# A change to a kernel

A Trainium2 kernel in raw Bass. Each change is traced through the code before it is run; then its result is given, and at the end why.

## The inputs

From the reference program:

~~~python
kernel_name = 'mk_decoder_preln_d1_seqx_r4_4040d3'
~~~

The reference program's inputs, by name, type and shape:

~~~text
x: float32 [16, 128, 256]
ctx_1024: float32 [16, 128, 256]
L0_attn_w_q: float32 [256, 256]
L0_attn_w_k: float32 [256, 256]
L0_attn_w_v: float32 [256, 256]
L0_xattn_Wq: float32 [8, 128, 256]
L0_xattn_bq: float32 [8, 128]
L0_xattn_Wk: float32 [8, 128, 256]
L0_xattn_bk: float32 [8, 128]
L0_xattn_Wv: float32 [8, 128, 256]
L0_xattn_bv: float32 [8, 128]
L0_xattn_Wc: float32 [256, 1024]
L0_xattn_bc: float32 [256]
L0_ffn_rw1: float32 [256, 256]
L0_ffn_rb1: float32 [256]
L0_ffn_rw2: float32 [256, 8]
L0_ffn_rb2: float32 [8]
L0_ffn_ew1: float32 [8, 256, 512]
L0_ffn_eb1: float32 [8, 512]
L0_ffn_ew2: float32 [8, 512, 256]
L0_ffn_eb2: float32 [8, 256]
~~~

## The kernel

This version passes the check below. Parts that the changes do not touch are left out, as marked.

~~~python
from contextlib import ExitStack
import numpy as np
import concourse.bass as bass
from concourse import mybir
F32 = mybir.dt.float32
F16 = mybir.dt.float16
BF16 = mybir.dt.bfloat16
U32 = mybir.dt.uint32
ALU = mybir.AluOpType
ACT = mybir.ActivationFunctionType
AX = mybir.AxisListType.X
P = 128
B, L, D = 16, 128, 256
GB = 4
G = B // GB
TOK = GB * L
KC = D // P
H, DH = 8, 128
DILATIONS = (1, 1, 2, 2, 4, 4, 8, 8)
WIN = 64
E, HID = 8, 512
MC = HID // P
PARTS = E + E // 2
EPS = 1e-5
NEG = -1e30
UP = 256.0
DOWN = 1.0 / (UP * UP)
MID = 16.0
MID_DOWN = 1.0 / (MID * UP)
ATTN_SCALE = DOWN * DOWN / float(D) ** 0.5
ROW = 2 * D + 2 * E
def bc(ap, shape):
    return ap.to_broadcast(shape)
class Room:
    def __init__(self, ap):
        self.ap, self.at = ap, 0
    def take(self, a, b):
        view = self.ap[:, self.at:self.at + a * b].rearrange("p (a b) -> p a b", a=a)
        self.at += a * b
        assert self.at <= self.ap.shape[1]
        return view
def attention_phase(nc, shared, dram, debug_out=None):
# ... lines 43 to 48 left out
    with ExitStack() as ctx:
        def sb(name, shape, dt=F32):
            return ctx.enter_context(nc.sbuf_tensor(name, shape, dt))
        def bank(name):
            return ctx.enter_context(nc.psum_tensor(name, [P, 512], F32))
        def sem(name):
            return ctx.enter_context(nc.semaphore(name))
# ... lines 56 to 115 left out
        TPA, TPB, PJ, SC, OV, OP = 8, 7, 18, (8, 6), 2, 6
        PROJ = 14
        HALVES = (slice(0, GB // 2), slice(GB // 2, GB))
        LAST = ((("sc", SC[0] * G - 3), ("sc", SC[1] * G - 2)), (("pj", PJ * G), ("pj", PJ * G)))
# ... lines 120 to 170 left out
            def part(c):
                sp.dma_start(raw[c % 2][:], staged[:, c]).then_inc(raw_in[c % 2], 16)
            def keep_part(c):
                sp.wait_ge(part_lo, c + 1)
                sp.dma_start(split[:, c], halves[c % 2][:]).then_inc(halves_out[c % 2], 16)
                if c + 2 < PARTS:
                    part(c + 2)
            def context(g):
                sp.wait_ge(c_lo, g)
                sp.dma_start(cg[:], c_t[g]).then_inc(cg_in, 16)
            def tokens(g):
                sp.wait_ge(ov_free, OV * (g - 1) + 2)
                sp.wait_ge(op_free, OP * (g - 1) + 2)
                sp.dma_start(xg[:], x_t[g]).then_inc(xg_in, 16)
# ... lines 185 to 215 left out
        def _(pool):
# ... lines 217 to 219 left out
            def power(k, n, bs=slice(0, GB)):
                pool.wait_ge(ln[k]["var"], n + 1)
                pool.tensor_tensor(rstd[:, bs], veps[:, bs], nhalf[:, bs], ALU.pow).then_inc(ln[k]["pow"], 1)
            def front(g, r=None):
                for i, dst in enumerate((qr, kr)):
                    pool.wait_ge(pj_free[0], PJ * g + i + 1)
                    pool.wait_ge(pj_free[1], PJ * g + i + 1)
                    if r is not None:
                        pool.wait_ge(max1, g)
                    pool.tensor_tensor(dst[:, 0, :], rope[:, 0, :], rope[:, 2, :], ALU.add)
                    pool.tensor_tensor(dst[:, 1, :], rope[:, 3, :], rope[:, 1, :], ALU.subtract)\
                        .then_inc(rope_add, 1)
                    if i == 0 and r is not None:
                        power(3, r)
                power(2, g)
# ... lines 235 to 239 left out
            def back(g, more):
                for n in range(8):
                    if n == 0 and more:
                        power(1, g + 1)
                    if n >= 2:
                        pool.wait_ge((tpA_full, tpB_full)[n % 2],
                                     (TPA * g + 4, TPB * g + 3)[n % 2] + (n - 2) // 2 + 1)
                    pool.wait_ge(inv2_done, 8 * g + n + 1)
                    pool.tensor_tensor(pn2[:, n % 2], p2[:, n % 2],
                                       inv2[:, n % 2, :].unsqueeze(2).to_broadcast([P, 4, P]), ALU.mult)\
                        .then_inc(norm2, 1)
# ... lines 251 to 260 left out
        def _(act):
            copy = lambda out, in_, scale=1.0: act.activation(out, in_, ACT.Copy, scale=scale)
            def high(k, n, dst, bs=slice(0, GB)):
                act.wait_ge(ln[k]["xn"], n + 1)
                copy(dst, xn[:, bs]).then_inc(ln[k]["hi"], 1)
            def early(g, part):
                if part == 0:
                    act.wait_ge(cg_in, 16 * (g + 1))
                    copy(ch[:], cg[:], UP).then_inc(c_hi, 1)
                else:
                    act.wait_ge(tpA_full, TPA * (g - 1) + 4)
                    high(1, g, nh[:])
            def turned(g, part):
                act.wait_ge(tpA_full, TPA * g + 1 + part)
                copy((xTh, cTh)[part][:], tpA[:].bitcast(F16)).then_inc(tpA_free, 1)
# ... lines 276 to 288 left out
            def rows_high(r):
                act.wait_ge(row_out, 16 * r + 16)
                high(3, r, row[:, :, 0:D])
            def router(r, u0, u1):
                for m in range(KC):
                    act.wait_ge(sc_full[m], (u0, u1)[m] + 2)
                    act.activation(th[:, m, :], sc[m][:], ACT.Tanh, bias=rb1half[:, m:m + 1],
                                   scale=0.5 * DOWN).then_inc(r_tanh, 1)
            def gate_exp(r):
                act.wait_ge(gdiff, r + 1)
                act.activation(ge[:], gd[:], ACT.Exp).then_inc(gexp, 1)
            def part_high(r, k):
                c = k % 2
                act.wait_ge(raw_in[c], 32 * r + 16 * (k // 2) + 16)
                act.wait_ge(halves_out[c], 32 * r + 16 * (k // 2) + 16)
                copy(halves[c][:, :, 0, :], raw[c][:], UP).then_inc(part_hi, 1)
            def weights_high(i, q, src):
                act.wait_ge(q, 16)
                copy(w2h[:, :, 1024 * i:1024 * i + 1024], src, UP).then_inc(w2_hi, 1)
            def front(g, r=None):
                if r is not None:
                    part_high(r, 1)
                for i, (bank_, full, free, use) in enumerate(((ov, ov_full, ov_free, OV * g), (op, op_full, op_free, OP * g))):
# ... lines 312 to 315 left out
                project(g, 0, range(2))
                if r is not None:
                    part_high(r, 2)
                    rows_high(r)
# ... lines 320 to 329 left out
                copy(pT1[:], tpA[:]).then_inc(tpA_free, 1)
                if r is not None:
                    act.wait_ge(sc_full[0], SC[0] * r + 7)
                    copy(rTh[:], sc0[:].bitcast(F16)).then_inc(sc_free[0], 1)
                project(g, 1, range(1))
                if r is not None:
                    part_high(r, 3)
                project(g, 1, range(1, 4))
                if r is not None:
                    act.wait_ge(rope_add, 2 * g + 2)
                    router(r, SC[0] * r + 6, SC[1] * r + 4)
# ... lines 341 to 345 left out
                high(2, g, nh[:])
                project(g, 1, range(4 if r is not None else 6, 8))
                act.wait_ge(tpA_full, TPA * g + 4)
                copy(xTh[:], tpA[:].bitcast(F16)).then_inc(tpA_free, 1)
# ... lines 350 to 354 left out
            def up_high(i):
                act.wait_ge(up_in[i], 16)
                e = slice(E // 2 + 2 * i, E // 2 + 2 * i + 2)
                copy(up[:, e, :, 0, :].rearrange("p e m d -> p (e m) d"),
                     up_f[:, 2 * i:2 * i + 2, :].rearrange("p e (m d) -> p (e m) d", m=MC), UP).then_inc(up_hi, 1)
            def back(g, more):
                project(g, 2, range(5))
                for n in range(8 + 4):
                    if n >= 4:
# ... lines 364 to 368 left out
                        copy(oTh[:, (m // 2) % 2, hh:hh + 4, :].rearrange("p a b -> p (a b)"), pj[m % 2][:], MID)\
                            .then_inc(o_hi, 1)
                    if more and n == 8:
                        early(g + 1, 0)
                    if more and n == 11:
                        part_high(g, 0)
                        turned(g + 1, 0)
                    if not more and n in (4, 6):
                        up_high((4, 6).index(n))
                    if n >= 8:
# ... lines 379 to 387 left out
                    last.then_inc(sc_free[s], 1)
                    if more and n == 0:
                        early(g + 1, 1)
                if more:
# ... lines 392 to 406 left out
            def last_high(h):
                high(3, G - 1 + h, row[:, HALVES[h], 0:D], HALVES[h])
            def last_turned(h):
                act.wait_ge(tpA_full, TPA * G + h + 1)
                t = slice(h * 2 * P, (h + 1) * 2 * P)
                copy(rTh[:, :, t], tpA[:].bitcast(F16).rearrange("p (c t) -> p c t", c=KC)[:, :, t]).then_inc(tpA_free, 1)
            def last_hidden(h):
                for m in range(KC):
                    name, use = LAST[h][m]
                    act.wait_ge(banks[name][1][m], use + 1)
                    t = slice(h * 2 * P, (h + 1) * 2 * P)
                    act.activation(th[:, m, t], banks[name][0][m][:, 0:2 * P], ACT.Tanh, bias=rb1half[:, m:m + 1],
                                   scale=0.5 * DOWN).then_inc(last_tanh, 1)
# ... lines 420 to 428 left out
        def _(dve):
            def norm(k, n, src, bs=slice(0, GB)):
                for b in range(bs.start, bs.stop):
                    last = dve.bn_stats(stats[:, b, :], src[:, b, :])
                last.then_inc(ln[k]["stats"], 1)
                dve.wait_ge(ln[k]["stats"], n + 1)
                dve.sem_inc(waited, 1)
                for b in range(bs.start, bs.stop):
                    last = dve.bn_aggr(mv[:, b, :], stats[:, b, :])
                last.then_inc(ln[k]["aggr"], 1)
                dve.wait_ge(ln[k]["aggr"], n + 1)
                dve.tensor_scalar(veps[:, bs], mv[:, bs, 1], EPS, None, ALU.add).then_inc(ln[k]["var"], 1)
            def normed(k, n, src, bs=slice(0, GB)):
                dve.wait_ge(ln[k]["pow"], n + 1)
                dve.tensor_scalar(rstd_up[:, bs], rstd[:, bs], UP, None, ALU.mult).then_inc(ln[k]["rstd"], 1)
                dve.wait_ge(ln[k]["rstd"], n + 1)
                for b in range(bs.start, bs.stop):
                    last = dve.tensor_scalar(xn[:, b, :], src[:, b, :], mv[:, b, 0:1], rstd_up[:, b:b + 1],
                                             ALU.subtract, ALU.mult)
                last.then_inc(ln[k]["xn"], 1)
            def low(k, n, hi, dst, bs=slice(0, GB)):
                dve.wait_ge(ln[k]["xn"], n + 1)
                dve.wait_ge(ln[k]["hi"], n + 1)
                dve.tensor_tensor(dst, xn[:, bs], hi, ALU.subtract).then_inc(ln[k]["lo"], 1)
            def context_low(g):
                dve.wait_ge(c_hi, g + 1)
                dve.scalar_tensor_tensor(out=cl[:], in0=cg[:], scalar=UP, in1=ch[:], op0=ALU.mult,
                                         op1=ALU.subtract).then_inc(c_lo, 1)
            def early(g, part):
                if part == 0:
                    dve.wait_ge(xg_in, 16 * (g + 1))
                    norm(1, g, xg)
                elif part == 1:
                    normed(1, g, xg)
                elif part == 2:
                    context_low(g)
                else:
                    dve.wait_ge(tpB_full, TPB * (g - 1) + 3)
                    low(1, g, nh[:], nl[:])
            def turned(g, part):
                dve.wait_ge(tpB_full, TPB * g + 1 + part)
                dve.tensor_copy((xTl, cTl)[part][:], tpB[:].bitcast(F16)).then_inc(tpB_free, 1)
            def weights_low2(i, src):
                dve.wait_ge(w2_hi, i + 1)
                dve.scalar_tensor_tensor(out=w2l[:, :, 1024 * i:1024 * i + 1024], in0=src, scalar=UP,
                                         in1=w2h[:, :, 1024 * i:1024 * i + 1024], op0=ALU.mult,
                                         op1=ALU.subtract).then_inc(w2_lo, 1)
            def part_low(r, k):
                dve.wait_ge(part_hi, 4 * r + k + 1)
                dve.scalar_tensor_tensor(out=halves[k % 2][:, :, 1, :], in0=raw[k % 2][:], scalar=UP,
                                         in1=halves[k % 2][:, :, 0, :], op0=ALU.mult, op1=ALU.subtract).then_inc(part_lo, 1)
            def weights_low(i):
                dve.wait_ge(up_hi, i + 1)
                e = slice(E // 2 + 2 * i, E // 2 + 2 * i + 2)
                dve.scalar_tensor_tensor(out=up[:, e, :, 1, :].rearrange("p e m d -> p (e m) d"),
                                         in0=up_f[:, 2 * i:2 * i + 2, :].rearrange("p e (m d) -> p (e m) d", m=MC),
                                         scalar=UP, in1=up[:, e, :, 0, :].rearrange("p e m d -> p (e m) d"),
                                         op0=ALU.mult, op1=ALU.subtract).then_inc(up_lo, 1)
            def base_half(h):
                bs = HALVES[h]
                dve.wait_ge(ln[3]["xn"], G + h)
                dve.scalar_tensor_tensor(out=x2[:, bs], in0=xn[:, bs], scalar=1.0 / UP, in1=x2[:, bs], op0=ALU.mult,
                                         op1=ALU.add).then_inc(base_done, 1)
            def rows_low_half(h):
                bs = HALVES[h]
                low(3, G - 1 + h, row[:, bs, 0:D], row[:, bs, D:2 * D], bs)
            def last_turned(h):
                dve.wait_ge(tpB_full, TPB * G + h + 1)
                t = slice(h * 2 * P, (h + 1) * 2 * P)
                dve.tensor_copy(rTl[:, :, t], tpB[:].bitcast(F16).rearrange("p (c t) -> p c t", c=KC)[:, :, t])\
                    .then_inc(tpB_free, 1)
            def last_hidden(h):
                t = slice(h * 2 * P, (h + 1) * 2 * P)
                for m in range(KC):
                    name, use = LAST[h][m]
                    free = banks[name][2][m]
                    dve.wait_ge(last_tanh, KC * h + m + 1)
                    dve.tensor_scalar(xb[:, m, t], banks[name][0][m][:, 0:2 * P], DOWN, rb1s[:, m:m + 1],
                                      ALU.mult, ALU.add).then_inc(free, 1)
                    dve.wait_ge(free, use + 1)
                    dve.scalar_tensor_tensor(out=xb[:, m, t], in0=th[:, m, t], scalar=1.0, in1=xb[:, m, t],
                                             op0=ALU.add, op1=ALU.mult).then_inc(last_hid, 1)
            def rows_low(r):
                normed(3, r, x2)
                dve.wait_ge(ln[3]["xn"], r + 1)
                dve.scalar_tensor_tensor(out=x2[:], in0=xn[:], scalar=1.0 / UP, in1=x2[:], op0=ALU.mult,
                                         op1=ALU.add).then_inc(base_done, 1)
                low(3, r, row[:, :, 0:D], row[:, :, D:2 * D])
            def router_turned(r, u1):
                dve.wait_ge(sc_full[1], u1 + 1)
                dve.tensor_copy(rTl[:], sc1[:].bitcast(F16)).then_inc(sc_free[1], 1)
            def router(r, u0, u1):
                for m in range(KC):
                    dve.wait_ge(r_tanh, KC * r + m + 1)
                    dve.tensor_scalar(xb[:, m, :], sc[m][:], DOWN, rb1s[:, m:m + 1], ALU.mult, ALU.add)\
                        .then_inc(sc_free[m], 1)
                    dve.wait_ge(sc_free[m], (u0, u1)[m] + 2)
                    dve.scalar_tensor_tensor(out=xb[:, m, :], in0=th[:, m, :], scalar=1.0, in1=xb[:, m, :],
                                             op0=ALU.add, op1=ALU.mult).then_inc(r_hid, 1)
# ... lines 528 to 565 left out
            def front(g, r=None):
                cosb = cosT.unsqueeze(1).to_broadcast([P, GB, P])
                sinb = sinT.unsqueeze(1).to_broadcast([P, GB, P])
                for i in range(2):
                    if r is not None or i:
                        dve.wait_ge(rope_add, 2 * g + i)
                    for half in range(2):
# ... lines 573 to 596 left out
                dve.reciprocal(inv1[:], sum1[:]).then_inc(inv1_done, 1)
                if r is not None:
                    part_low(r, 1)
                    part_low(r, 2)
# ... lines 601 to 614 left out
                normed(2, g, x1)
                if r is not None:
                    router(r, SC[0] * r + 6, SC[1] * r + 4)
                low(2, g, nh[:], nl[:])
                if r is not None:
                    part_low(r, 3)
                dve.wait_ge(tpB_full, TPB * g + 3)
# ... lines 622 to 635 left out
            def back(g, more):
                def sums(n):
                    s = n % 2
                    dve.wait_ge(sc_free[s], (SC[0] * g + 1, SC[1] * g)[s] + n // 2 + 1)
                    if n >= 2:
                        dve.wait_ge(norm2, 8 * g + n - 1)
                    dve.reciprocal(inv2[:, s, :], sum2[:, s, :]).then_inc(inv2_done, 1)
                def transposed(m):
                    full, free, src = ((tpA_full, tpA_free, tpA), (tpB_full, tpB_free, tpB))[m % 2]
                    dve.wait_ge(full, ((TPA * g + 4), (TPB * g + 3))[m % 2] + m // 2 + 1)
                    if m >= 2:
                        dve.wait_ge(pj_full[m % 2], PJ * g + PROJ + m // 2)
                    dve.tensor_copy(pT2[:, m % 2].rearrange("p a b -> p (a b)"), src[:]).then_inc(free, 1)
                def outputs_low(m):
                    hh = 4 * (m % 2)
                    dve.wait_ge(o_hi, 8 * g + m + 1)
                    dve.scalar_tensor_tensor(out=oTl[:, (m // 2) % 2, hh:hh + 4, :].rearrange("p a b -> p (a b)"),
                                             in0=pj[m % 2][:], scalar=MID,
                                             in1=oTh[:, (m // 2) % 2, hh:hh + 4, :].rearrange("p a b -> p (a b)"),
                                             op0=ALU.mult, op1=ALU.subtract).then_inc(pj_free[m % 2], 1)
# ... lines 656 to 658 left out
                for n in range(8 + 5):
# ... lines 660 to 678 left out
                    if n in (2, 3, 4, 5, 6, 8):
                        sums(n - 1)
                    if more and n == 2:
                        early(g + 1, 3)
                    if 3 <= n < 10:
                        transposed(n - 2)
                    if n in (4, 5, 6, 8, 10, 11):
                        outputs_low(n - 4)
                    if not more and n in (8, 9):
                        weights_low(n - 8)
                    if more and n == 12:
                        part_low(g, 0)
                    if n in (7, 9, 11, 12):
# ... lines 692 to 696 left out
                        dve.scalar_tensor_tensor(out=x2[:, b, :], in0=op[:, 0:D], scalar=MID_DOWN, in1=x1[:, b, :],
                                                 op0=ALU.mult, op1=ALU.add).then_inc(op_free, 1)
                    if more and n == 10:
                        early(g + 1, 2)
                    if more and n in (11, 12):
                        turned(g + 1, n - 11)
                    if not more and n == 9:
                        dve.wait_ge(op_free, OP * g + 2 + 2)
                        norm(3, G - 1, x2, HALVES[0])
                    if not more and n == 10:
                        normed(3, G - 1, x2, HALVES[0])
                    if not more and n == 11:
                        rows_low_half(0)
                dve.wait_ge(op_free, OP * (g + 1))
# ... lines 711 to 739 left out
        def _(pe):
            def transposes(bankA, bankB, hi, lo, fullA, fullB, lows, n):
                for dst, src, full in ((bankA, hi, fullA), (bankB, lo, fullB)):
                    if full is fullB:
                        pe.wait_ge(lows, n)
                    view = dst[:].bitcast(F16)
                    for c in range(KC):
                        for b in range(GB):
                            last = pe.transpose(view[:, c * TOK + b * P:c * TOK + (b + 1) * P],
                                                src(b, c), identh[:])
                    last.then_inc(full, 1)
            def three(out, whi, wlo, xhi, xlo):
                terms = [(c, w, v) for c in range(KC) for w, v in ((whi, xhi), (whi, xlo), (wlo, xhi))]
                for i, (c, w, v) in enumerate(terms):
                    last = pe.matmul(out, w(c), v(c), start=(i == 0), stop=(i == len(terms) - 1))
                return last
            def turn_tokens(g, after=True):
                pe.wait_ge(ln[1]["hi"], g + 1)
                if after:
                    pe.wait_ge(tpA_free, TPA * g)
                    pe.wait_ge(tpB_free, TPB * g)
                transposes(tpA, tpB, lambda b, c: nh[:, b, c * P:(c + 1) * P],
                           lambda b, c: nl[:, b, c * P:(c + 1) * P], tpA_full, tpB_full, ln[1]["lo"], g + 1)
            def turn_context(g):
                pe.wait_ge(tpA_free, TPA * g + 1)
                pe.wait_ge(tpB_free, TPB * g + 1)
                pe.wait_ge(c_hi, g + 1)
                transposes(tpA, tpB, lambda b, c: ch[:, b, c * P:(c + 1) * P],
                           lambda b, c: cl[:, b, c * P:(c + 1) * P], tpA_full, tpB_full, c_lo, g + 1)
# ... lines 769 to 783 left out
            def turn_rows(r, u0, u1):
                pe.wait_ge(ln[3]["hi"], r + 1)
                pe.wait_ge(sc_free[0], u0)
                pe.wait_ge(sc_free[1], u1)
                transposes(sc0, sc1, lambda b, c: row[:, b, c * P:(c + 1) * P],
                           lambda b, c: row[:, b, D + c * P:D + (c + 1) * P], sc_full[0], sc_full[1],
                           ln[3]["lo"], r + 1)
            def router_hidden(r, u0, u1):
                pe.wait_ge(r1_hi, 2)
                pe.wait_ge(r1_lo, 1)
                pe.wait_ge(sc_free[0], u0 + 1)
                pe.wait_ge(sc_free[1], u1 + 1)
                for m in range(KC):
                    three(sc[m][:], lambda c: r1h[:, c, m * P:(m + 1) * P], lambda c: r1l[:, c, m * P:(m + 1) * P],
                          lambda c: rTh[:, c, :], lambda c: rTl[:, c, :]).then_inc(sc_full[m], 1)
            def logits(r, u0):
                pe.wait_ge(r_in, 64)
                pe.wait_ge(r_hid, KC * (r + 1))
                pe.wait_ge(sc_free[0], u0 + 2)
                for b in range(GB):
                    for m in range(KC):
                        last = pe.matmul(sc0[:, b * E:(b + 1) * E], xb[:, m, b * P:(b + 1) * P], rw2s[:, m, :],
                                         start=(m == 0), stop=(m == KC - 1))
                last.then_inc(sc_full[0], 1)
            def front(g, r=None):
                pe.wait_ge(tpA_free, TPA * g + 1)
                pe.wait_ge(tpB_free, TPB * g + 1)
                for i in range(4):
                    if r is None and i == 2:
                        turn_context(0)
                    if r is not None or i >= 2:
                        pe.wait_ge(pj_free[i % 2], PJ * g + i // 2)
                    three(pj[i % 2][:], lambda c: w1h[:, c, i * P:(i + 1) * P], lambda c: w1l[:, c, i * P:(i + 1) * P],
                          lambda c: xTh[:, c, :], lambda c: xTl[:, c, :]).then_inc(pj_full[i % 2], 1)
                first = ((ov, ov_full, ov_free, OV * g), (op, op_full, op_free, OP * g))
                for i, (bank_, full, free, use) in enumerate(first):
                    if r is not None:
                        pe.wait_ge(free, use)
                    for b in (2 * i, 2 * i + 1):
# ... lines 823 to 845 left out
                project(g, 0, range(4, 8))
                if r is not None:
                    turn_rows(r, SC[0] * r + 6, SC[1] * r + 4)
                else:
# ... lines 850 to 857 left out
                pe.wait_ge(tpA_free, TPA * g + 3)
                for i, (bank_, full, free, use) in enumerate(first):
                    pe.wait_ge(free, use + 1)
                    for b in (2 * i, 2 * i + 1):
# ... lines 862 to 864 left out
                project(g, 1, range(1, 4))
                if r is not None:
                    router_hidden(r, SC[0] * r + 6, SC[1] * r + 4)
                if r is None:
# ... lines 869 to 875 left out
                transposes(tpA, tpB, lambda b, c: nh[:, b, c * P:(c + 1) * P],
                           lambda b, c: nl[:, b, c * P:(c + 1) * P], tpA_full, tpB_full, ln[2]["lo"], g + 1)
                if r is not None:
                    logits(r, SC[0] * r + 6)
            def back(g, more):
# ... lines 881 to 883 left out
                def turn_quad(m):
                    dst, full, free, use = ((tpA, tpA_full, tpA_free, TPA * g + 4),
                                            (tpB, tpB_full, tpB_free, TPB * g + 3))[m % 2]
                    pe.wait_ge(norm2, 8 * g + m + 1)
                    pe.wait_ge(free, use + m // 2)
                    for i in range(4):
                        last = pe.transpose(dst[:, i * P:(i + 1) * P], pn2[:, m % 2, i, :], ident)
                    last.then_inc(full, 1)
                for n in range(8 + 4):
# ... lines 893 to 913 left out
                    if 4 <= n < 10:
                        turn_quad(n - 2)
                    if n == 2 or 4 <= n < 11:
                        m = max(n - 3, 0)
                        b, h0 = m // 2, 4 * (m % 2)
# ... lines 919 to 926 left out
                    if n == 3:
                        turn_quad(1)
                    if n == 11 and more:
                        turn_tokens(g + 1)
                    if n in (6, 8, 10, 11):
# ... lines 932 to 937 left out
                        for h in range(H):
                            for k, (o, w) in enumerate(((oTh, wch), (oTl, wch), (oTh, wcl))):
                                last = pe.matmul(op[:, 0:D], o[:, b % 2, h, :], w[:, h, :],
                                                 start=(h == 0 and k == 0), stop=(h == H - 1 and k == 2))
                        last.then_inc(op_full, 1)
                if more:
                    turn_context(g + 1)
            def keep_warm(bank_, count):
                for _ in range(count):
                    pe.matmul(bank_[:], still[:, 0:P], still[:], start=True, stop=True, skip_group_check=True)
# ... lines 948 to 974 left out
            def last_hidden(h):
                t = slice(h * 2 * P, (h + 1) * 2 * P)
                pe.wait_ge(tpA_free, TPA * G + h + 1)
                pe.wait_ge(tpB_free, TPB * G + h + 1)
                for m in range(KC):
                    name, use = LAST[h][m]
                    bank_, full, free = (x[m] for x in banks[name])
                    pe.wait_ge(free, use)
                    three(bank_[:, 0:2 * P], lambda c: r1h[:, c, m * P:(m + 1) * P], lambda c: r1l[:, c, m * P:(m + 1) * P],
                          lambda c: rTh[:, c, t], lambda c: rTl[:, c, t]).then_inc(full, 1)
            def last_logits(h):
                pe.wait_ge(last_hid, KC * (h + 1))
                for b in range(HALVES[h].start, HALVES[h].stop):
                    for m in range(KC):
                        last = pe.matmul(ov[:, b * E:(b + 1) * E], xb[:, m, b * P:(b + 1) * P], rw2s[:, m, :],
                                         start=(m == 0), stop=(m == KC - 1))
                return last
# ... lines 992 to 1001 left out
SLOTS = 3
STEPS = 6
LAG = 2
TILES = (B * L * 2 + E * (P - 1)) // P
TURNS = -(-TILES // STEPS)
TRAIL = 2 * LAG + SLOTS
assert TILES % SLOTS == 0 and STEPS % SLOTS == 0
SKIP = 8192
RW = ROW // 2
CONSTS = (("before", P), ("iota_p", P), ("iota_t", TILES), ("steps", B), ("less", E * E), ("token", B), ("iota8", E),
          ("ident", P), ("octal", STEPS))
def expert_phase(nc, shared, dram, out):
# ... lines 1014 to 1018 left out
    before, iota_p, iota_t, steps, less, token, iota8, _, octal = (cols[k] for k, _ in CONSTS)
    with ExitStack() as ctx:
        def sb(name, shape, dt=F32):
            return ctx.enter_context(nc.sbuf_tensor(name, shape, dt))
        def bank(name):
            return ctx.enter_context(nc.psum_tensor(name, [P, 512], F32))
        def sem(name):
            return ctx.enter_context(nc.semaphore(name))
# ... lines 1027 to 1035 left out
        over = sb("over", [P, E, B])
        ntiles, mixed, first, last_t, first_s = (sb("ntiles", [P, E]), sb("mixed", [P, E, E]), sb("first", [P, E]),
                                                 sb("last_t", [P, E]), sb("first_s", [P, E]))
        count = sb("count", [P, E])
# ... lines 1040 to 1043 left out
        ACT_ONES = 10
        ONES = (2 * B - ACT_ONES) // 2
# ... lines 1046 to 1080 left out
        tp_full, tp_free = sem("tp_full"), sem("tp_free")
        h_full, silu_done, h_hi, h_lo = (sem(n) for n in ("h_full", "silu_done", "h_hi", "h_lo"))
        y_full, y_free = sem("y_full"), sem("y_free")
        last_row = sem("last_row")
        z0_in, z1_in = ([sem(f"z{k}_in{g}") for g in range(G)] for k in range(2))
# ... lines 1086 to 1117 left out
        def _(pool):
            def gather(t):
                s = t % SLOTS
                if t >= SLOTS:
                    pool.wait_ge(tp_free, t - SLOTS + 1)
                pool.indirect_dma_start(got[s][:], None, rows,
                                        bass.IndirectOffsetOnAxis(src_row[:, t:t + 1], 0),
                                        bounds_check=B * L - 1, oob_is_err=False).then_inc(gathered[s], 16)
            def scatter(t):
                s = t % SLOTS
                if t == 0:
                    pool.wait_ge(dst_done, 1)
                pool.wait_ge(h_lo, min(t + LAG + 1, TILES))
                pool.wait_ge(y_free, t + 2)
                pool.indirect_dma_start(picked, bass.IndirectOffsetOnAxis(dst_row[:, t:t + 1], 0), ys[s][:], None,
                                        bounds_check=2 * B * L - 1, oob_is_err=False).then_inc(scattered[s], 16)
# ... lines 1134 to 1156 left out
            def silu(t, s, after=True):
                if after:
                    act.wait_ge(h_lo, t - SLOTS + 1)
                e = act.value_load(texp_i[0:1, bass.ds(t, 1)], min_val=0, max_val=E - 1)
                act.wait_ge(h_full, t + 1)
                for m in range(MC):
                    last = act.activation(hT[s][:, m, :], hb[s][:, m * P:(m + 1) * P], ACT.Silu,
                                          bias=b1[:, bass.ds(e * MC + m, 1)], scale=DOWN)
                last.then_inc(silu_done, 1)
                act.wait_ge(silu_done, t + 1)
                if after:
                    act.wait_ge(y_full, t - SLOTS + 1)
                act.activation(hTh[s][:], hT[s][:], ACT.Copy, scale=MID).then_inc(h_hi, 1)
            for t in range(TILES):
                silu(t, t % SLOTS, after=t >= SLOTS)
            for s in range(SLOTS):
                act.wait_ge(scattered[s], 16 * (TILES // SLOTS))
            for g in range(1, G, 2):
                act.dma_start(z[:, 1, g * GB:(g + 1) * GB], picked_t[1, g]).then_inc(z1_in[g], 16)
            for g in range(1, G, 2):
                act.wait_ge(fin_done, g + 1)
                act.dma_start(out_t[g], z[:, 0, g * GB:(g + 1) * GB]).then_inc(out_done, 16)
        @block.vector
        def _(dve):
            step = [0]
            def done(ins):
                step[0] += 1
                ins.then_inc(chain, 1)
                dve.wait_ge(chain, step[0])
            dve.sem_inc(y_free, 1)
            dve.tensor_scalar(gs[:], ge[:], 1.0, None, ALU.add)
            dve.tensor_copy(beforeh[:], before)
            dve.memset(onesh[:], 1.0)
            for k in range(2):
                ins = dve.tensor_tensor(hot[:, k], iota8.unsqueeze(1).to_broadcast([P, B, E]),
                                        eidx[:, :, k:k + 1].to_broadcast([P, B, E]), ALU.is_equal)
            done(ins)
            done(dve.tensor_tensor(both[:], hot[:, 0], hot[:, 1], ALU.add))
            dve.tensor_tensor(sign[:], eidx[:, :, 0], eidx[:, :, 1], ALU.is_lt)
            done(dve.reciprocal(g1[:], gs[:]))
            dve.tensor_scalar(sign[:], sign[:], 2.0, -1.0, ALU.mult, ALU.add)
            dve.tensor_copy(iotah[:], iota_p)
            done(dve.tensor_tensor(g2[:], ge[:], g1[:], ALU.mult))
            dve.tensor_tensor(m1[:], m1[:], g1[:].unsqueeze(2).to_broadcast([P, GB, E]), ALU.mult)
            dve.tensor_tensor(m2[:], m2[:], g2[:].unsqueeze(2).to_broadcast([P, GB, E]), ALU.mult)
            done(dve.tensor_tensor(signed[:, 0], sign[:], token, ALU.mult))
            dve.tensor_scalar(signed[:, 1], signed[:, 0], -1.0, None, ALU.mult)
            dve.tensor_tensor(row[:, :, 2 * D:ROW].bitcast(F32), m1[:], m2[:], ALU.add).then_inc(last_row, 1)
            dve.memset(texp_all[:], 0.0)
            dve.wait_ge(rank_full, 1)
            done(dve.tensor_copy(count[:], rank[:, B * E:(B + 1) * E]))
            done(dve.tensor_tensor(over[:], count[:].unsqueeze(2).to_broadcast([P, E, B]),
                                   steps.unsqueeze(1).to_broadcast([P, E, B]), ALU.is_gt))
            done(dve.tensor_reduce(ntiles[:], over[:], AX, ALU.add))
            done(dve.tensor_tensor(mixed[:], ntiles[:].unsqueeze(1).to_broadcast([P, E, E]),
                                   less.rearrange("p (a b) -> p a b", a=E), ALU.mult))
            done(dve.tensor_reduce(first[:], mixed[:], AX, ALU.add))
            done(dve.tensor_scalar(first_s[:], first[:], float(P), None, ALU.mult))
            done(dve.tensor_tensor(place[:], rank[:, 0:B * E].rearrange("p (b e) -> p b e", b=B),
                                   first_s[:].unsqueeze(1).to_broadcast([P, B, E]), ALU.add))
            done(dve.tensor_tensor(placed[:].rearrange("p k b e -> p k (b e)"),
                                   hot[:].rearrange("p k b e -> p k (b e)"),
                                   place[:].rearrange("p b e -> p (b e)").unsqueeze(1).to_broadcast([P, 2, B * E]),
                                   ALU.mult))
            done(dve.tensor_reduce(slot[:], placed[:].rearrange("p k b e -> p (k b) e"), AX, ALU.add))
            done(dve.tensor_copy(sloti[:], slot[:]))
            dve.tensor_scalar(ti[:], sloti[:], 7, None, ALU.arith_shift_right)
            done(dve.tensor_scalar(ri[:], sloti[:], P - 1, None, ALU.bitwise_and))
            dve.tensor_copy(tf[:], ti[:])
            dve.tensor_scalar(minus_r[:], ri[:, 0:ACT_ONES], -1.0, None, ALU.mult).then_inc(minus_done, 1)
            done(dve.tensor_copy(rf[:], ri[:]))
            dve.tensor_tensor(hot_t[:], iotah[:, 0:TILES].unsqueeze(1).to_broadcast([P, 2 * B, TILES]),
                              tf[:].unsqueeze(2).to_broadcast([P, 2 * B, TILES]), ALU.is_equal).then_inc(hot_t_done, 1)
            for q in range(ACT_ONES, 2 * B, ONES):
                dve.tensor_tensor(hot_r[:, q:q + ONES, :], iotah[:].unsqueeze(1).to_broadcast([P, ONES, P]),
                                  rf[:, q:q + ONES].unsqueeze(2).to_broadcast([P, ONES, P]), ALU.is_equal)\
                    .then_inc(row_ones, 1)
            dve.wait_ge(b2_hi, 1)
            dve.scalar_tensor_tensor(out=b2l[:], in0=b2f[0:E, :], scalar=UP, in1=b2[0:E, :], op0=ALU.mult,
                                     op1=ALU.subtract).then_inc(b2_lo, 1)
            dve.wait_ge(table_full, 1)
            done(dve.tensor_copy(inv[:], table[:, 0:TILES]))
            done(dve.scalar_tensor_tensor(out=mag[:], in0=inv[:], scalar=-1.0, in1=inv[:], op0=ALU.mult, op1=ALU.max))
            dve.tensor_scalar(src_row[:], mag[:], -1.0, 0.0, ALU.add, ALU.max).then_inc(idx_done, 1)
            done(dve.tensor_tensor(last_t[:], first[:], ntiles[:], ALU.add))
            done(dve.tensor_tensor(below[:], last_t[:].unsqueeze(1).to_broadcast([P, TILES, E]),
                                   iota_t.unsqueeze(2).to_broadcast([P, TILES, E]), ALU.is_le))
            done(dve.tensor_reduce(texp, below[:], AX, ALU.add))
            done(dve.tensor_scalar(texp, texp, float(E - 1), None, ALU.min))
            done(dve.tensor_copy(texp_i[:], texp))
            dve.sem_inc(texp_done, 1)
            done(dve.tensor_tensor(digits[:], texp_all[:].rearrange("p (i s) -> p i s", s=STEPS),
                                   octal.unsqueeze(1).to_broadcast([P, TURNS, STEPS]), ALU.mult))
            done(dve.tensor_reduce(packed[:], digits[:], AX, ALU.add))
            dve.tensor_copy(packed_i[:], packed[:]).then_inc(packed_done, 1)
            dve.tensor_scalar(size[:], mag[:], -1.0, None, ALU.add)
            dve.tensor_scalar(isneg[:], inv[:], 0.0, float(B * L), ALU.is_lt, ALU.mult)
            done(dve.tensor_scalar(iszero[:], inv[:], 0.0, float(SKIP), ALU.is_equal, ALU.mult))
            done(dve.tensor_tensor(dsum[:], size[:], isneg[:], ALU.add))
            dve.tensor_tensor(dst_row[:], dsum[:], iszero[:], ALU.add).then_inc(dst_done, 1)
            def hidden_low(t, k):
                s = k % SLOTS
                dve.wait_ge(h_hi, t + 1)
                dve.scalar_tensor_tensor(out=hTl[s][:], in0=hT[s][:], scalar=MID, in1=hTh[s][:], op0=ALU.mult,
                                         op1=ALU.subtract).then_inc(h_lo, 1)
            def take(t, k, after=True):
                s = k % SLOTS
                e = dve.value_load(texp_i[0:1, bass.ds(t, 1)], min_val=0, max_val=E - 1)
                dve.wait_ge(tp_full, t + 1)
                dve.tensor_copy(xt[s][:].rearrange("p a b -> p (a b)"), tp[:].bitcast(F16)[:, 0:4 * P])
                if after:
                    dve.wait_ge(y_free, t - STEPS + 2)
                dve.tensor_scalar(gate[k % STEPS][:], got[s][:].bitcast(F32)[:, bass.ds(e + D, 1)], MID_DOWN, None,
                                  ALU.mult).then_inc(tp_free, 1)
            def weigh(t, k, n, after=True):
                s = k % SLOTS
                if after:
                    dve.wait_ge(scattered[s], 16 * n)
                dve.wait_ge(y_full, t + 1)
                g = gate[k % STEPS]
                dve.tensor_scalar(ys[s][:], yb[s][:, 0:D], g[:], None, ALU.mult).then_inc(y_part, 1)
                dve.wait_ge(y_part, t + 1)
                dve.scalar_tensor_tensor(out=ys[s][:], in0=yb[s][:, D:2 * D], scalar=g[:], in1=ys[s][:],
                                         op0=ALU.mult, op1=ALU.add).then_inc(y_free, 1)
            take(0, 0, after=False)
            take(1, 1, after=False)
            done(dve.tensor_scalar(early[:], iota_t.rearrange("p (n s) -> p n s", s=SLOTS)[:, :, 0], first[:, E - 1:E], None,
                                   ALU.is_lt))
            done(dve.tensor_reduce(early_n[:], early[:], AX, ALU.add))
            dve.tensor_scalar(early_i[:], early_n[:], 16.0, 16.0, ALU.mult, ALU.max).then_inc(early_done, 1)
            for t in range(TILES + LAG):
                if t + 2 < TILES:
                    take(t + 2, t + 2, after=t + 2 >= STEPS)
                if t >= LAG:
                    weigh(t - LAG, t - LAG, (t - LAG) // SLOTS, after=t - LAG >= SLOTS)
                if t < TILES:
                    hidden_low(t, t)
            dve.wait_ge(base_in, 16)
            for g in range(G):
                b = slice(g * GB, (g + 1) * GB)
                dve.wait_ge(z0_in[g], 16)
                dve.tensor_tensor(z[:, 0, b], z[:, 0, b], base[:, b, :], ALU.add).then_inc(summed, 1)
            for g in range(G):
                b = slice(g * GB, (g + 1) * GB)
                dve.wait_ge(summed, g + 1)
                dve.wait_ge(z1_in[g], 16)
                dve.tensor_tensor(z[:, 0, b], z[:, 0, b], z[:, 1, b], ALU.add).then_inc(fin_done, 1)
        @block.tensor
        def _(pe):
            LOAD_AT = 4
            def keep_warm(count):
                for _ in range(count):
                    pe.matmul(hb[0][:], identh[:], identh[:].unsqueeze(1).to_broadcast([P, 4, P]), start=True, stop=True,
                              skip_group_check=True)
            keep_warm(6)
            pe.wait_ge(chain, 2)
            flat = both[:].rearrange("p b e -> p (b e)")
            pe.matmul(rank[:, 0:B * E], beforeh[:], flat, start=True, stop=True, skip_group_check=True)
            for b in range(B):
                n = B - b
                ins = pe.matmul(rank[:, (b + 1) * E:(B + 1) * E].rearrange("p (n e) -> p n e", n=n), onesh[:],
                                both[:, b:b + 1, :].to_broadcast([P, n, E]), start=False, stop=True,
                                skip_group_check=True)
            ins.then_inc(rank_full, 1)
            for n in range(4, 18):
                pe.wait_ge(chain, n)
                keep_warm(1)
            pe.wait_ge(hot_t_done, 1)
            keep_warm(6)
            pe.wait_ge(pay_done, 1)
            for q in range(2 * B):
                j = (q + ACT_ONES) % (2 * B)
                if j == 0:
                    pe.wait_ge(act_ones, 1)
                elif j >= ACT_ONES and (j - ACT_ONES) % ONES == 0:
                    pe.wait_ge(row_ones, (j - ACT_ONES) // ONES + 1)
                ins = pe.matmul(table[:, 0:TILES], hot_r[:, j, :], pay[:, j, :], start=(q == 0), stop=(q == 2 * B - 1))
            ins.then_inc(table_full, 1)
            keep_warm(6)
            pe.wait_ge(idx_done, 1)
            keep_warm(14)
            def turn(t, k, n):
                s = k % SLOTS
                pe.wait_ge(gathered[s], 16 * n)
                pe.wait_ge(tp_free, t)
                g = got[s][:].bitcast(F16)
                v = tp[:].bitcast(F16)
                for j in range(4):
                    ins = pe.transpose(v[:, j * P:(j + 1) * P], g[:, j * P:(j + 1) * P], identh[:])
                ins.then_inc(tp_full, 1)
            down_rows = down[:].rearrange("p e m k d -> p (e m k d)")
            up_rows = up[:].rearrange("p e m k d -> p (e m k d)")
            next_turn = ctx.enter_context(pe.register("next_turn"))
            def load(i):
                pe.reg_load(next_turn, packed_i[0:1, i:i + 1])
            def experts():
                w = pe.snap(next_turn, min_val=0, max_val=E ** STEPS - 1)
                return [(w >> (3 * k)) & (E - 1) for k in range(STEPS)]
            def step(t, k, e, before, first=False):
                s, q = k % SLOTS, (k - LAG) % SLOTS
                if e is not None:
                    pe.wait_ge(tp_free, t + 1)
                for m in range(MC):
                    j = 0
                    for c in range(KC) if e is not None else ():
                        for w, x in ((0, c), (0, KC + c), (1, c)):
                            at = e * (2 * MC * D) + ((c * HID + m * P) // D * 2 + w) * D + m * P % D
                            ins = pe.matmul(hb[s][:, m * P:(m + 1) * P], up_rows[:, bass.ds(at, P)], xt[s][:, x, :],
                                            start=(j == 0), stop=(j == 3 * KC - 1))
                            j += 1
                    if m == MC - 1 and e is not None:
                        ins.then_inc(h_full, 1)
                    if before is None:
                        continue
                    if m == 0:
                        pe.wait_ge(h_lo, t - LAG + 1)
                        if not first:
                            pe.wait_ge(y_free, t - LAG - SLOTS + 2)
                    at = before * (2 * MC * D) + m * 2 * D
                    pe.matmul(yb[q][:], hTh[q][:, m, :], down_rows[:, bass.ds(at, 2 * D)],
                              start=(m == 0), stop=False, skip_group_check=True)
                    pe.matmul(yb[q][:, 0:D], hTl[q][:, m, :], down_rows[:, bass.ds(at, D)],
                              start=False, stop=False, skip_group_check=True)
                if before is not None:
                    pe.matmul(yb[q][:, 0:D], pick[:, bass.ds(before * P, P)], b2[:], start=False, stop=True,
                              skip_group_check=True).then_inc(y_full, 1)
            turn(0, 0, 1)
            turn(1, 1, 1)
            pe.wait_ge(up_lo, 2)
            pe.wait_ge(split_in, 80)
            pe.wait_ge(packed_done, 1)
            load(0)
            before, own = None, experts()
            for t in range(TILES + LAG):
                k = t % STEPS
                if k == 0 and 0 < t < TILES:
                    before, own = own, experts()
                if t == LAG:
                    pe.wait_ge(b2_lo_in, 16)
                step(t, t, own[k] if t < TILES else None, (own[k - LAG] if k >= LAG else before[k - LAG]) if t >= LAG else None,
                     first=t - LAG < SLOTS)
                if k == LOAD_AT and t // STEPS + 1 < TURNS:
                    load(t // STEPS + 1)
                if t + 2 < TILES:
                    turn(t + 2, t + 2, (t + 2) // SLOTS + 1)
def extra_data(np, n, data):
    f = np.float32
    p = np.arange(P)
    row = lambda v: np.tile(np.asarray(v, f), (P, 1))
    up_w = n["L0_ffn_ew1"].reshape(E, KC, P, HID).transpose(2, 0, 1, 3).reshape(P, E, KC * HID)
    down_w = n["L0_ffn_ew2"].reshape(E, MC, P, D).transpose(2, 0, 1, 3).reshape(P, E, MC * D)
    data["staged"] = np.concatenate([down_w, up_w[:, 0:E // 2]], axis=1).reshape(P, PARTS, MC, D)
    data["late"] = up_w[:, E // 2:E]
    data["eb1"] = n["L0_ffn_eb1"].reshape(E, MC, P).transpose(2, 0, 1).reshape(P, E * MC)
    data["pick_expert"] = np.repeat(np.tile(16.0 * np.eye(E), (2, 1)), P, axis=1).astype(np.float16)
    data["pick_expert"] = np.concatenate([data["pick_expert"], np.zeros((P - 2 * E, E * P), np.float16)])
    data["eb2"] = np.concatenate([n["L0_ffn_eb2"], np.zeros((P - E, D), n["L0_ffn_eb2"].dtype)])
    data["disp"] = np.concatenate([
        (p[:, None] < p[None, :]).astype(f), row(p), row(np.arange(TILES)), row(P * np.arange(B)),
        row((np.arange(E)[None, :] < np.arange(E)[:, None]).reshape(-1)),
        (P * np.arange(B)[None, :] + p[:, None] + 1).astype(f), row(np.arange(E)), np.eye(P, dtype=f),
        row(float(E) ** np.arange(STEPS))], axis=1)
def build(nc, a, out):
    shared = {"rows": nc.dram_tensor("rows", [B * L, ROW // 2], U32, kind="Internal").ap(),
              "picked": nc.dram_tensor("picked", [2 * B * L, D], F32, kind="Internal").ap(),
              "base": nc.dram_tensor("resid", [B * L, D], F32, kind="Internal").ap(),
              "split": nc.dram_tensor("split", [P, PARTS, MC, 2, D], F16, kind="Internal").ap()}
    with ExitStack() as ctx:
        for name, shape, dt in (("eidx", [P, B, 2], F32),
                                ("dc", [P, sum(n for _, n in CONSTS)], F32), ("identh", [P, P], F16),
                                ("up_f", [P, E, KC * HID], F32), ("up", [P, E, MC, 2, D], F16),
                                ("down", [P, E, MC, 2, D], F16),
                                ("row", [P, GB, ROW], F16), ("ge", [P, GB], F32), ("gs", [P, GB], F32),
                                ("g1", [P, GB], F32), ("g2", [P, GB], F32), ("m1", [P, GB, E], F32),
                                ("m2", [P, GB, E], F32)):
            shared[name] = ctx.enter_context(nc.sbuf_tensor(name, shape, dt))
        for name in ("up_hi", "up_lo", "row_out", "base_out", "split_in"):
            shared[name] = ctx.enter_context(nc.semaphore(name))
        shared["up_in"] = [ctx.enter_context(nc.semaphore(f"up_in{i}")) for i in range(2)]
        at, shared["cols"] = 0, {}
        for name, n in CONSTS:
            shared["cols"][name] = shared["dc"][:, at:at + n]
            at += n
        attention_phase(nc, shared, tuple(a[k] for k in ("x", "ctx", "w1", "w2", "wc", "xbias", "bc", "rw1", "rb1", "rw2",
                                                         "rb2", "consts", "disp", "staged", "late")))
        expert_phase(nc, shared, tuple(a[k] for k in ("eb1", "eb2", "pick_expert")), out)
def shape_constants(np):
    f = np.float32
    i = np.arange(D // 2, dtype=f)
    theta = np.power(f(10000.0), (f(-2.0) * (i - f(1.0)) / f(D)).astype(f)).astype(f)
    ang = (np.arange(L, dtype=f)[:, None] * theta[None, :]).astype(f)
    q = np.arange(L)[:, None]
    k = np.arange(L)[None, :]
    masks = [np.where(k <= q, 0.0, NEG)]
    for d in (1, 2, 4, 8):
        off = k - q
        ok = (off % d == 0) & (off // d >= -((WIN - 1) // 2)) & (off // d <= WIN - 1 - (WIN - 1) // 2)
        masks.append(np.where(ok, 0.0, NEG))
    return np.concatenate([np.cos(ang).T, np.sin(ang).T] + masks, axis=1).astype(f)
def kernel(**inputs):
    import numpy as np
    import concourse.bacc as bacc
    from concourse.bass_utils import run_bass_kernel_spmd
    def chunks(a):
        return a.reshape(KC, P, -1).transpose(1, 0, 2)
    n = {k: np.asarray(v) for k, v in inputs.items()}
    wq, wk, wv = n["L0_attn_w_q"], n["L0_attn_w_k"], n["L0_attn_w_v"]
    data = {
        "x": n["x"],
        "ctx": n["ctx_1024"],
        "w1": chunks(np.concatenate([wq[0::2], wq[1::2], wk[0::2], wk[1::2], wv], axis=0).T),
        "w2": chunks(np.concatenate([n["L0_xattn_" + w].reshape(H * DH, D) for w in ("Wk", "Wv", "Wq")], axis=0).T),
        "wc": n["L0_xattn_Wc"].T.reshape(H, DH, D).transpose(1, 0, 2),
        "xbias": np.concatenate([n["L0_xattn_" + w].T for w in ("bq", "bk", "bv")], axis=1),
        "bc": n["L0_xattn_bc"],
        "rw1": chunks(n["L0_ffn_rw1"]),
        "rb1": n["L0_ffn_rb1"].reshape(KC, P).T,
        "rw2": chunks(n["L0_ffn_rw2"]),
        "rb2": n["L0_ffn_rb2"],
        "consts": shape_constants(np),
    }
    extra_data(np, n, data)
    nc = bacc.Bacc("TRN2", target_bir_lowering=False, num_devices=1)
    arrays, aps = {}, {}
    for name, a in data.items():
        arrays["in_" + name] = np.ascontiguousarray(a)
        aps[name] = nc.dram_tensor("in_" + name, a.shape, mybir.dt.from_np(a.dtype), kind="ExternalInput").ap()
    out = nc.dram_tensor("out", [B, L, D], F32, kind="ExternalOutput").ap()
    build(nc, aps, out)
    r = run_bass_kernel_spmd(nc, [arrays], core_ids=[0])
    return r.results[0]["out"]
~~~

## The check

Each version is built for the chip and then run in the instruction-level simulator with its race detector on. The run must end, and the outputs must be finite and agree with the reference within bounds. A version can fail by a data race, a semaphore race, a deadlock, NaN or inf, wrong values, a read of memory that it has not written, or a refusal by the build. The simulator fills memory that was never written with NaN and refuses most reads of bytes that still belong to an earlier tile.

## Change 1, to the kernel above

~~~diff
--- before.py
+++ after.py
@@ -1354,7 +1354,7 @@
                 return [(w >> (3 * k)) & (E - 1) for k in range(STEPS)]
             def step(t, k, e, before, first=False):
                 s, q = k % SLOTS, (k - LAG) % SLOTS
-                if e is not None:
+                if t < 1 or t == TILES - 1:
                     pe.wait_ge(tp_free, t + 1)
                 for m in range(MC):
                     j = 0
@@ -1370,8 +1370,6 @@
                         continue
                     if m == 0:
                         pe.wait_ge(h_lo, t - LAG + 1)
-                        if not first:
-                            pe.wait_ge(y_free, t - LAG - SLOTS + 2)
                     at = before * (2 * MC * D) + m * 2 * D
                     pe.matmul(yb[q][:], hTh[q][:, m, :], down_rows[:, bass.ds(at, 2 * D)],
                               start=(m == 0), stop=False, skip_group_check=True)
~~~

### Trace

1. Hunk 1, in `step`: `if e is not None:` before `pe.wait_ge(tp_free, t + 1)` becomes `if t < 1 or t == TILES - 1:`. It touches semaphore `tp_free`, buffers `xt[s]` and `gate`, and bank `tp`. Hunk 2, same function: `if not first: pe.wait_ge(y_free, t - LAG - SLOTS + 2)` goes. It touches `y_free` and banks `yb[q]`. The parameter `first` stays, unused.

2. Constants: TILES = (16·128·2 + 8·127)//128 = 5112//128 = 39, SLOTS = 3, STEPS = 6, LAG = 2. The PE loop runs t = 0..40, with `e` present for t = 0..38. The old first wait therefore ran at t = 0..38; the new one runs at t = 0 and t = 38.

3. Who needs that wait? `step(t)` reads `xt[s][:, x, :]`, written in `take(t)` by `dve.tensor_copy(xt[s]...)`, followed by the gate `tensor_scalar` with `.then_inc(tp_free, 1)`. The (t+1)th increment belongs to tile t. Can PE start step 1 before `take(1)` ends?

4. Look at `turn(t + 2, ...)` after each step: inside it, `pe.wait_ge(tp_free, t)` with its own argument. After step 0, `turn(2)` waits `tp_free >= 2`, exactly what step 1 asked for. After step 17, `turn(19)` waits for 19, which is step 18's old value. After step 36, `turn(38)` waits for 38+0 = 38, step 37's old value. After step 37, t + 2 = 39 is not below TILES, so no turn runs; step 38 needs 39 and keeps its own wait. At t = 0 the wait for 1 also remains. Steps 39 and 40 issue no up matmuls. Every value removed had already been waited for on the same PE queue.

5. Could PE's reorder window defeat this? The Trainium skill's TensorE page allows only LDWEIGHTS to move ahead; matmuls stay in program order. Here `xt` is the moving operand, and the stationary `up_rows` is not being rewritten. Nothing opens there.

6. Hunk 2. Let u = t - 2 be the tile written into `yb[u % 3]`. The last reader of that bank is `weigh(u-3)`, whose final `scalar_tensor_tensor` increments `y_free`. With the initial `dve.sem_inc(y_free, 1)`, `weigh(u-3)` brings the count to u - 1, and the removed wait asked for t - 3 = u - 1. So the wait guarded a PE write against a DVE read of one bank, a collision according to the PSUM page of the Trainium skill.

7. Is another guard left? Just above stands `pe.wait_ge(h_lo, t - LAG + 1)`, value u + 1, met by `hidden_low(u)`. `h_lo` has only that producer, once per tile. In the DVE loop the order at trip t' is `take(t'+2)`, `weigh(t'-2)`, `hidden_low(t')`. `hidden_low(u)` thus follows `weigh(u-2)`, which follows `weigh(u-3)` of trip u - 1.
   - First reuse: t = 5, u = 3, bank 0, old reader `weigh(0)` at trip 2; the wait is for `hidden_low(3)`, trip 3, after `weigh(1)`.
   - Middle: t = 20, u = 18, reader `weigh(15)` at trip 17; `hidden_low(18)` is at trip 18.
   - Last: t = 40, u = 38, reader `weigh(35)` at trip 37; `hidden_low(38)` is at trip 38.

8. Does completion of `hidden_low(u)` imply completion of `weigh(u-3)`? The skill's VectorE page describes a strict sequence in which the next op waits for the pipe to empty, though a read after write between DVE ops may still see stale data, and an op that is not held may start earlier. Here the dependence is a PSUM read against a later PE write, not a DVE readback. Between them lie `take(u+2)`, both ops of `weigh(u-2)` with `dve.wait_ge(y_part, ...)` on the increment of an op issued after `weigh(u-3)`'s last one, and `hidden_low(u)` itself. The read is several completed ops old. `take` likewise publishes `xt` through the following op's increment.

9. Other things the `y_free` wait might carry: `hb[s]` reuse at step t needs `silu(t-3)`; step t-1 waited `h_lo >= t-2`, which follows `h_hi` of tile t-3. `hTh` and `hTl` reuse goes through ACT's `y_full` wait. The `ys` buffers are guarded by `scattered`, and `scatter` keeps its own `y_free` wait. Nothing falls away.

10. Deadlock: only waits leave, no increment changes, and the DVE and pool waits on `y_free` still have the same increments. Part of `weigh`, named as left out, belongs to other printed code and does not decide this.

11. Weighing: both deletions are covered by remaining waits. The riskiest access is PE's start matmul into `yb[q]` against `weigh(u-3)`, closed by `pe.wait_ge(h_lo, t - LAG + 1)` with DVE order. The forecast is a pass.

Verdict before the run: it passes the check (chance of passing: 92 in 100).

### Result

The version passed the check. It also gave the right result on a Trainium2 chip.

## Why change 1 passed

A near version failed with a data race:

~~~text
RaceCondition: Single-core race (core 0)
READ(xt2) without proper synchronization with prior op WRITE(xt2) which is DVE instruction #811, but this READ is only synchronized with DVE instructions through #810.
Prior Instruction I-5929 : DVE TensorCopy wait:S[tp_full]>=39 out=[dt.float16@xt2_set:[[512, 128], [1, 512]]] in=[dt.float16@rank_set:[[1024, 128], [1, 512]]] 
Current Instruction I-11941 :  PE Matmult out=[dt.float32@h2_set:[[512, 128], [1, 128]]] in=[dt.float16@xt2_set:[[512, 128], [1, 128]], dt.float16@up_set:R[PE_tmp_11939][[16384, 128], [1, 128]]] start_tensor_calc=True stop_tensor_calc=False tile_size=(128, 128) tile_position=(0, 0) 
~~~

From that version to this one:

~~~diff
--- before.py
+++ after.py
@@ -1355,5 +1355,5 @@
             def step(t, k, e, before, first=False):
                 s, q = k % SLOTS, (k - LAG) % SLOTS
-                if e is not None and t < 2:
+                if t < 1 or t == TILES - 1:
                     pe.wait_ge(tp_free, t + 1)
                 for m in range(MC):
~~~

The easiest place to break was the last tile. `step` reads `xt[s]`, which `take` writes before its `tp_free` increment. For tiles 1 to 37 the dropped wait repeats one already on the PE queue: `turn(t + 2, ...)`, called at the end of step t, executes `pe.wait_ge(tp_free, t)` with its argument t + 2, the value step t + 1 used to ask for. After step 37 the guard `if t + 2 < TILES` is false, so no turn waits for 39. Only `t == TILES - 1` in the new condition supplies it; `t < 1` covers step 0.

The near version waited only for `t < 2`, so step 38 had no `tp_free` wait. Its message shows this: the PE matmul reads `xt2` (38 % 3 = 2) against the DVE copy that waits `S[tp_full]>=39`, the one of `take` for tile 38, with PE synchronized through #810 but not #811.

The removed `y_free` wait is covered by `pe.wait_ge(h_lo, t - LAG + 1)`: `hidden_low(u)` is issued after `weigh(u-2)`, whose `y_part` wait comes after the last read of `yb` by `weigh(u-3)`. The rule, from the code: a wait may go where an earlier wait on that queue already implies it.

The trace in hindsight. The forecast was right. Step 4 decided it: `turn(38)` waits for 38, no turn follows step 37, and step 38 "keeps its own wait" for 39; the near version's message confirms that this wait is needed. Step 7's trips recount correctly: `weigh(0)` at trip 2, `weigh(15)` at 17, `weigh(35)` at 37.

False, step 10: "Part of `weigh`, named as left out": the `weigh` that increments `y_free` is printed whole under `@block.vector`. Inexact, step 8: `take(u+2)` lies between only up to u = 36, since `if t + 2 < TILES` drops it for u = 37 and 38; the other ops listed there remain, so the conclusion stands.

Step 8 rests partly on DVE order plus the `y_part` wait; the pass settles the doubt for the checker, and the reported correct chip result agrees for that run.

To carry over. When a per-iteration wait is thinned because another call already waits for the same count, run the loop's last trips: check where that other call stops, and keep the wait for the iterations it no longer covers.
